# A change to a kernel

A Trainium2 kernel in raw Bass. Each change is traced through the code before it is run; then its result is given, and at the end why.

## The inputs

From the reference program:

~~~python
kernel_name = 'mk_decoder_preln_d1_seqx_r4_4c4cb6'
~~~

The reference program's inputs, by name, type and shape:

~~~text
x: float32 [4, 512, 512]
ctx_2048: float32 [4, 64, 512]
itok_Sx4_0_63: int32 [512, 4]
L0_attn_Wq: float32 [512, 1536]
L0_attn_Wk: float32 [512, 1536]
L0_attn_Wv: float32 [512, 3072]
L0_attn_conv_q: float32 [1536, 4]
L0_attn_conv_k: float32 [1536, 4]
L0_attn_conv_v: float32 [3072, 4]
L0_attn_Wb: float32 [512, 16]
L0_attn_Wa: float32 [512, 16]
L0_attn_A_log: float32 [16]
L0_attn_dt_bias: float32 [16]
L0_attn_Wg: float32 [512, 3072]
L0_attn_norm_weight: float32 [192]
L0_attn_Wo: float32 [3072, 512]
L0_xattn_desc_router: float32 [64, 512]
L0_xattn_W_q: float32 [512, 512]
L0_xattn_b_q: float32 [512]
L0_ffn_gate_w: float32 [2048, 512]
L0_ffn_gate_b: float32 [2048]
L0_ffn_val_w: float32 [2048, 512]
L0_ffn_val_b: float32 [2048]
L0_ffn_out_w: float32 [512, 2048]
L0_ffn_out_b: float32 [512]
~~~

## The kernel

This version passes the check below. Parts that the changes do not touch are left out, as marked.

~~~python
from contextlib import ExitStack
import numpy as np
import concourse.bass as bass
from concourse import mybir
P = 128
F32 = mybir.dt.float32
F16 = mybir.dt.float16
BF16 = mybir.dt.bfloat16
I32 = mybir.dt.int32
U32 = mybir.dt.uint32
ALU = mybir.AluOpType
ACT = mybir.ActivationFunctionType
AXX = mybir.AxisListType.X
ds = bass.ds
B, T, D = 4, 512, 512
H, DK, DV = 16, 96, 192
KC = D // P
NT = B * T // P
CH = T // P
HB = P // 2
LV = 6
QKV = 2 * DK + DV
NS = H * CH
# ... lines 24 to 26 left out
SH, SW = 64.0, 1024.0
SHW = SH * SW
LN_EPS, EPS = 1e-5, 1e-6
SO = 4.0
# ... lines 31 to 41 left out
C_NU = 3 * P
# ... lines 43 to 68 left out
def over(ap, axis, n):
    a = ap.unsqueeze(axis)
    shape = list(a.shape)
    shape[axis] = n
    return a.broadcast_to(shape)
DELTA_SIGNALS = """par_in st_a_in st_g_in st_o_in wa_high wg_high
    const_ready wa_ready wg_ready wide_ready wo_ready
    proj_done tap0_done tail_done corr_ready conv_done tanh_done silu_done tok_done tok_read ss_done kappa_done V_ready
    Gm_ready dif_done E_ready Em_ready key_done Dn_ready qk_done LT_ready PT_ready
# ... lines 78 to 84 stand in the diff
        return ctx.enter_context(nc.sbuf_tensor("d_" + name, shape, dt))
# ... lines 86 to 93 stand in the diff
        "mhalf": sb("mhalf", [P, B]),
        "XTb": sb("XTb", [N_BLOCK, C_B * C_B]),
        "Y16": sb("Y16", [P, B, 2, C_B]),
        "Y32": sb("Y32", [P, B, HB // 2]),
# ... lines 98 to 106 stand in the diff
TILE_ORDER = ((2, 3, 0, 1), (2, 3, 0, 1), (2, 3, 0, 1), (3, 0, 1, 2))
ON_SCALAR = ((2, 3), (2, 3), (2, 3), (2,))
ON_VECTOR = ((0, 1), (0, 1), (0, 1), (3, 0, 1))
def turned(b, p):
# ... lines 111 to 118 stand in the diff
        def sb(name, shape, dt=F32):
            return ctx.enter_context(nc.sbuf_tensor("n_" + name, shape, dt))
        def sem(name):
            return ctx.enter_context(nc.semaphore("n_" + name))
# ... lines 123 to 125 left out
        half = sb("half", [P, CH])
# ... lines 127 to 148 left out
        par_in = sem("par_in")
# ... lines 150 to 165 left out
        def _(sp):
# ... lines 167 to 172 left out
            sp.dma_start(wab[:, :, H:], io["L0_attn_Wb"].rearrange("(k p) h -> p k h", p=P)).then_inc(par_in, 16)
            sp.dma_start(dtb[:, :], io["L0_attn_dt_bias"].partition_broadcast(P)).then_inc(par_in, 16)
            sp.dma_start(alog[:, :], io["L0_attn_A_log"].partition_broadcast(P)).then_inc(par_in, 16)
# ... lines 176 to 184 stand in the diff
            sp.dma_start(cw[DK:P, :, 0, :], cv[0:v0]).then_inc(s["par_in"], 16)
            sp.dma_start(cw[:, :, 1, :], cv[v0:v1]).then_inc(s["par_in"], 16)
            sp.dma_start(cw[0:DK, :, 2, :], ck).then_inc(s["par_in"], 16)
# ... lines 188 to 194 left out
        def _(pool):
# ... lines 196 to 204 left out
            nc.gpsimd.memset(phalf[:, :], 0.5).then_inc(s["const_ready"], 1)
            nc.gpsimd.memset(mone[:, :], -1.0).then_inc(s["const_ready"], 1)
            nc.gpsimd.memset(XT[:, :, :], 0.0).then_inc(s["const_ready"], 1)
# ... lines 208 to 218 stand in the diff
            scale(1)
            scale(2)
            pool.wait_ge(par_in, 64)
            nc.gpsimd.tensor_scalar(wab[:, :, :], wab[:, :, :], SW, None, ALU.mult).then_inc(g_small, 1)
            pool.wait_ge(g_small, 2)
            nc.gpsimd.tensor_copy(wabh[:, :, :], wab[:, :, :]).then_inc(g_small, 1)
# ... lines 225 to 231 stand in the diff
            nc.gpsimd.tensor_scalar(eb[:, :, :], eb[:, :, :], 1.0, None, ALU.add).then_inc(g_small, 1)
# ... lines 233 to 391 left out
    first, second = tiles["first"][c % 2], tiles["second"][c % 2]
# ... lines 393 to 427 left out
class Step:
    def __init__(self, n, k, u, project=True, turn=True, recur=True, output=True):
        self.n, self.k, self.c = n, k, u % CH
        self.cp = (u + 2) % CH
# ... lines 432 to 443 stand in the diff
    if 0 <= st.n < N_J // 2:
        return [2 * st.n + place]
    if TERN <= st.n < TERN + N_J // 2:
        return [N_J + 2 * (st.n - TERN) + place]
    return []
def stage_delta_rule(nc, io, keep):
# ... lines 450 to 457 stand in the diff
        def sem(name):
            return ctx.enter_context(nc.semaphore("d_" + name))
        st_a = st[:, 0:KC * QKV].rearrange("p (k n) -> p k n", k=KC)
# ... lines 461 to 467 stand in the diff
# ... lines 468 to 470 left out
        share = sb("share", [P, 3, B, 3])
# ... lines 472 to 476 left out
        Dn = sb("Dn", [P, B])
# ... lines 478 to 480 left out
# ... lines 481 to 487 stand in the diff
# ... lines 488 to 490 left out
        part = sb("part", [N_BLOCK, C_B * C_B // 4])
# ... lines 492 to 498 left out
        on = sb("on", [P, B, DV])
        junk = sb("junk", [P, B, DV])
        diag = junk[:, :, :].rearrange("p b v -> p (b v)")[:, 0:B * P].rearrange("p (b t) -> p b t", b=B)
# ... lines 502 to 509 stand in the diff
# ... lines 510 to 528 left out
        ident = cst[:, C_ID:C_ID + P]
        U = cst[:, C_U:C_U + P]
        held = keep["held"]
        def hold(eng, sem, value):
            eng.wait_ge(sem, value)
            if not isinstance(value, int):
                eng.sem_inc(held[str(eng.engine)], 1)
        def past(eng, name, value):
            if not isinstance(value, int):
                if eng.engine == nc.vector.engine:
                    eng.wait_ge(s[name], value)
                else:
                    hold(eng, s[name], value)
            elif value > 0:
                eng.wait_ge(s[name], value)
        @block.sync
        def _(sp):
# ... lines 546 to 555 left out
            sp.dma_start(bq[:, :], io["L0_xattn_b_q"].rearrange("(k p) -> p k", p=P), allow_slow_non_contiguous=True).then_inc(s["set_in"], 16)
            for e in range(KC):
                sp.dma_start(Wq[e], io["L0_xattn_W_q"][e * P:(e + 1) * P, :]).then_inc(s["set_in"], 16)
# ... lines 559 to 567 stand in the diff
# ... lines 568 to 572 left out
            def next_weights(i):
                if i:
                    past(sp, "fw_done", i if i <= N_J else 2 * i - N_J)
                if i > N_J:
                    j = i - 1 - N_J
                    sp.dma_start(tern_in[j // N_C][:, j % N_C, :], ft[:, :]).then_inc(tern_out, 16)
                if i < 2 * N_J:
                    sp.dma_start(fw[:, :], weight_chunk(i % N_J)).then_inc(s["fw_in"], 16)
# ... lines 581 to 588 left out
            def scatter(st):
                m = st.n + 1
                past(sp, "X_loaded", 64 * m)
                for at, tile, name, value, stored in ((1, XTb, "rec_done", 13 * m + 13, "XT_stored"), (0, Xb, "Xb_ready", m + 1, "X_stored")):
                    past(sp, name, value)
                    dst = img[at].rearrange("(q x) -> q x", q=N_BLOCK)[:, 0:C_B * HB].rearrange("q (r e) -> q r e", e=HB)[:, :, 0:C_B]
                    sp.dma_start(dst, tile[:, :].rearrange("q (r e) -> q r e", e=C_B)).then_inc(s[stored], 16)
                past(sp, "d_done", 2 * m)
                for which, stored in ((1, "XT_stored"), (0, "X_stored")):
                    past(sp, stored, 16 * m + 16)
                    for h in range(2):
                        hf, at = slice(h * HB, (h + 1) * HB), h * (HB // C_B) * I_STRIDE
                        tile = XT[hf, :, hf] if which else X[hf, h, :, :]
# ... lines 602 to 608 stand in the diff
# ... lines 609 to 612 left out
                if st.c == CH - 1 and st.k + 1 < H:
# ... lines 614 to 622 stand in the diff
        @block.gpsimd
        def _(pool):
# ... lines 625 to 628 left out
            def carry(st):
                m = st.n + 2
                past(pool, "tail_done", 3 * m)
                for back in (3, 2, 1):
# ... lines 633 to 639 left out
                    nc.gpsimd.tensor_tensor(corr[:, :, :, 0:back], corr[:, :, :, 0:back], share[:, :, :, 0:back], ALU.add).then_inc(s["corr_ready"], 1)
# ... lines 641 to 652 stand in the diff
                hold(pool, s["kappa_done"], 4 * m + 3)
                past(pool, "tok_read", B * m + B)
                past(pool, "d_done", 2 * m - 2)
# ... lines 656 to 667 stand in the diff
                if st.output:
                    past(pool, "ssq_done", B * n)
                    nc.gpsimd.tensor_scalar(ms[:, :], sso[:, :], NORM / DV, None, ALU.mult).then_inc(s["r_ready"], 1)
                    past(pool, "r_ready", 3 * n - 2)
                    nc.gpsimd.tensor_tensor(ms[:, :], ms[:, :], epsq[st.pm][:, :], ALU.add).then_inc(s["r_ready"], 1)
                    past(pool, "r_ready", 3 * n - 1)
                    past(pool, "on_ready", B * n - B)
                    nc.gpsimd.tensor_tensor(rn[:, :], ms[:, :], mhalf[:, :], ALU.pow).then_inc(s["r_ready"], 1)
# ... lines 676 to 690 left out
                        nc.gpsimd.tensor_copy(bqb[:, :, :], over(bq[:, :], 2, P)).then_inc(s["const_ready"], 1)
# ... lines 692 to 703 left out
                if st.turn:
                    values(m, st.pm)
# ... lines 706 to 721 stand in the diff
                if j == 0 and st.cp == 0 and part == 0:
# ... lines 723 to 725 left out
                terms = [(w, x, k) for w, x in ((0, hhi), (1, hhi), (0, hlo)) for k in range(KC)]
# ... lines 727 to 813 left out
            def gates(st, pair, tiles=(0, 1)):
                n = st.n
                if 0 in tiles:
# ... lines 817 to 823 stand in the diff
                    for e, (x, w, k) in enumerate(terms):
                        last = nc.tensor.matmul(bank[(4, 7)[pair]][:, i * DV:(i + 1) * DV], x[:, k, tile * P:(tile + 1) * P], wg[w][:, k, :],
# ... lines 826 to 828 left out
            def pair_of(st, done, pair, at, lhsT, rhs, rows=P, product=True):
# ... lines 830 to 832 left out
                for i in range(2):
# ... lines 834 to 871 stand in the diff
# ... lines 872 to 874 left out
            def set_scores(at):
                if at == 0:
                    past(pe, "tok_read", B * NS)
                    past(pe, "S_ready", B * NS)
# ... lines 879 to 885 stand in the diff
# ... lines 886 to 888 left out
            def step(st):
# ... lines 890 to 917 left out
                if not st.recur:
# ... lines 919 to 923 left out
                    if n == -1:
                        pe.wait_ge(s["set_in"], 96)
                        for d in range(KC):
# ... lines 927 to 933 stand in the diff
# ... lines 934 to 937 left out
                        for e in range(KC):
# ... lines 939 to 949 stand in the diff
# ... lines 950 to 994 left out
# ... lines 995 to 1019 stand in the diff
# ... lines 1020 to 1022 left out
# ... lines 1023 to 1028 stand in the diff
                if n == TERN - 1:
# ... lines 1030 to 1036 left out
        def _(a):
# ... lines 1038 to 1051 left out
            def high_a(h, q):
                a.wait_ge(s["st_a_in"], (h + 1) * 64)
                past(a, "proj_done", (h - 1) * 3 * CH)
                nc.scalar.activation(wa[q][0][:, :, :], st_a[:, :, :], ACT.Copy, scale=SW).then_inc(s["wa_high"], 1)
            def high_g(k):
# ... lines 1057 to 1067 stand in the diff
                    nc.scalar.activation(fw[:, :], fw[:, :], ACT.Abs, accum_out=fsum[:, i // N_C, i % N_C:i % N_C + 1]).then_inc(s["fw_done"], 1)
# ... lines 1069 to 1076 left out
            def tokens(st, i):
                m = st.n + 1
                past(a, "tok_done", B * m + i + 1)
                if i == 0:
                    past(a, "V_ready", m - 1)
                    past(a, "K2_ready", B * st.n)
                nc.scalar.activation(tok[st.pm][:, i, :], bank[2][:, 0:QKV], ACT.Copy).then_inc(s["tok_read"], 1)
            def step(st):
# ... lines 1085 to 1137 left out
                        a.sem_inc(s["qs_read"], 2)
# ... lines 1139 to 1151 left out
                def squares():
# ... lines 1153 to 1155 left out
                    for i in range(B):
                        if i % 2 == 0:
                            past(a, "O_ready", 2 * n + i // 2 + 1)
# ... lines 1159 to 1173 stand in the diff
                def heads(place):
                    if place == 0 and st.c == 0 and st.recur:
                        high_g(st.k)
# ... lines 1177 to 1183 stand in the diff
                    tanh(st, 0)
# ... lines 1185 to 1210 left out
                def copies(at):
                    for i in range(B):
                        a.wait_ge(ss_["xT_done"], B * at + i + 1)
                        if at:
                            a.wait_ge(ss_["sc_done"], B * (at - 1) + i + 1)
                        nc.scalar.activation(xT[i], bank[i % 2][:, :], ACT.Copy).then_inc(ss_["xT_ready"], 1)
                def exponential(at):
                    a.wait_ge(ss_["gap_ready"], at + 1)
                    nc.scalar.activation(chosen(at)["eg"], chosen(at)["gap"], ACT.Exp).then_inc(ss_["eg_ready"], 1)
# ... lines 1220 to 1224 left out
                P_, T_, R_, O_ = st.project, st.turn, st.recur, st.output
# ... lines 1226 to 1238 stand in the diff
            def low_a(h, q):
# ... lines 1240 to 1246 left out
            def conv(st, j, tap):
                q, t = 3 * (st.n + 2) + j, ORDER[j]
                if tap == 1:
                    v.wait_ge(s["tap0_done"], q + 1)
                else:
                    v.wait_ge(s["conv_done"], 4 * q + tap - 1)
                yy, pp = y[(st.p + j) % 2], bank[(st.p + j) % 2][:, :].rearrange("p (b t) -> p b t", b=B)
                nc.vector.scalar_tensor_tensor(out=yy[:, :, tap:], in0=pp[:, :, 0:P - tap], scalar=cw[:, ds(st.kp, 1), t, 3 - tap],
                                               in1=yy[:, :, tap:], op0=ALU.mult, op1=ALU.add)\
                    .then_inc(s["conv_done"], 2 if tap == 3 and st.cp == 0 else 1)
                if tap == 3 and st.cp:
                    v.wait_ge(s["conv_done"], 4 * q + 3)
                    v.wait_ge(s["corr_ready"], 5 * carried(st.n + 3))
                    nc.vector.tensor_tensor(yy[:, :, 0:3], yy[:, :, 0:3], corr[:, t, :, :], ALU.add).then_inc(s["conv_done"], 1)
# ... lines 1261 to 1275 left out
            def step(st):
# ... lines 1277 to 1343 left out
                        v.sem_inc(s["W_ready"], 2)
# ... lines 1345 to 1349 left out
                def gate_pair(pair):
                    v.wait_ge(s["gtanh_done"], 2 * n + pair + 1)
                    nc.vector.scalar_tensor_tensor(out=gate[:, 2 * pair:2 * pair + 2, :].rearrange("p b v -> p (b v)"), in0=thg[:, :],
                                                   scalar=1.0, in1=bank[(4, 7)[pair]][:, 0:2 * DV], op0=ALU.add, op1=ALU.mult).then_inc(s["gate_ready"], 1)
# ... lines 1354 to 1387 left out
                def gated():
# ... lines 1389 to 1392 left out
                    for i in range(B):
                        nc.vector.scalar_tensor_tensor(out=on[:, i, :], in0=O[:, i, :], scalar=rn[:, i:i + 1], in1=gate[:, i, :],
# ... lines 1395 to 1415 stand in the diff
                            v.wait_ge(s["stat"], B * at + i + 1)
                            nc.vector.bn_aggr(smv[:, i * CH + at, :], fw[:, i * 6:i * 6 + 6]).then_inc(s["aggr"], 1)
                P_, T_, R_, O_ = st.project, st.turn, st.recur, st.output
                def rec(i):
                    return T_, lambda: recursion(i)
# ... lines 1421 to 1470 left out
                def select(at):
                    if at == 0:
                        v.wait_ge(s["wo_ready"], 2 * H)
                    select_set(nc, v, ss_, at, bank[2][:, 0:B * NSET], set_rstd, cb, cst[:, C_IOTA:C_IOTA + NSET], chosen(at))
                def share(at):
                    set_share(nc, v, ss_, at, chosen(at)["eg"], chosen(at)["den"], w0)
# ... lines 1477 to 1479 left out
                if n == 0:
# ... lines 1481 to 1499 stand in the diff
    x_sb, cst, bank, ffn_mv, M, cb, smv, gam = (keep[k] for k in ("x", "cst", "bank", "ffn_mv", "M", "cb", "smv", "gam"))
    wgT, wvT, woT, grow, vb, ob = (keep[k] for k in ("wgT", "wvT", "woT", "grow", "vb", "ob"))
    NH, FB, HF = FF // P, FF // 512, FF // 2
    with ExitStack() as ctx:
        def sb(name, shape, dt=F32):
            return ctx.enter_context(nc.sbuf_tensor("s_" + name, shape, dt))
        def sem(name):
            return ctx.enter_context(nc.semaphore("s_" + name))
# ... lines 1508 to 1513 left out
        half = sb("half", [P, B])
# ... lines 1515 to 1522 left out
        first = [sb(f"first{q}", [P, B, NSET]) for q in range(2)]
# ... lines 1524 to 1530 left out
        rows = nc.dram_tensor("gate_rows", (3, FF), BF16).ap()
# ... lines 1532 to 1564 left out
        ident = cst[:, C_ID:C_ID + P]
        iota = cst[:, C_IOTA:C_IOTA + NSET]
        row = [i * CH + c for c in range(CH) for i in range(B)]
        def past(eng, sem, value):
            if value > 0:
                eng.wait_ge(sem, value)
# ... lines 1571 to 1708 left out
            def output(t):
                past(pe, ffn["out_ready"], t)
                for k in range(NH):
                    if k % 8 == 0:
                        pe.wait_ge(ffn["aqT_ready"], 2 * t + k // 8 + 1)
                    last = nc.tensor.matmul(bank[5][:, :], aqT[:, k, :], woT[:, k, :], start=(k == 0), stop=(k == NH - 1))
                last.then_inc(ffn["out_done"], 1)
# ... lines 1716 to 1736 left out
            def copies(c):
                for i in range(B):
                    a.wait_ge(s["xT_done"], B * c + i + 1)
                    nc.scalar.activation(xT[i][:, :, :].rearrange("p k t -> p (k t)"), bank[i][:, :], ACT.Copy).then_inc(s["xT_ready"], 1)
            def exponential(c):
                a.wait_ge(s["gap_ready"], c + 1)
                nc.scalar.activation(eg[:, c - 2, :], gap[:, c - 2, :], ACT.Exp).then_inc(s["eg_ready"], 1)
# ... lines 1744 to 1766 left out
            def silu(t, f):
                fsl = slice(f * 512, (f + 1) * 512)
                if f == 0:
                    a.wait_ge(ffn["fs_ready"], 2 * t + 2)
                    past(a, ffn["aq_ready"], 2 * (t - 1))
                a.wait_ge(ffn["gate_done"], t * FB + f + 1)
                nc.scalar.activation(zg[t % 2][:, fsl], bank[f % 2][:, :], ACT.Silu, scale=fs[t % 3][:, 0:1]).then_inc(ffn["silu_ready"], 1)
# ... lines 1774 to 1809 left out
            def select(c):
                select_set(nc, v, s, c, bank[4 + c][:, 0:B * NSET], rstd, cb, iota, chosen(c))
            def share(c):
                set_share(nc, v, s, c, eg[:, c - 2, :], den[:, c - 2, :], w0)
# ... lines 1814 to 1944 left out
        keep = {
            "x": ctx.enter_context(nc.sbuf_tensor("x", [P, NT, D], F32)),
            "cst": ctx.enter_context(nc.sbuf_tensor("cst", [P, C_ALL], F32)),
            "M": ctx.enter_context(nc.sbuf_tensor("M", [P, KC, NSET], F32)),
            "cb": ctx.enter_context(nc.sbuf_tensor("cb", [P, CH, NSET], F32)),
            "smv": ctx.enter_context(nc.sbuf_tensor("smv", [P, NT, 2], F32)),
            "gam": ctx.enter_context(nc.sbuf_tensor("gam", [P, N_W], F32)),
            "bank": [ctx.enter_context(nc.psum_tensor(f"bank{i}", [P, 512], F32)) for i in range(8)],
# ... lines 1953 to 1968 left out
            keep["delta"] = delta_tiles(nc, attn)
# ... lines 1970 to 1985 left out
    arrays, io = {}, {}
# ... lines 1987 to 1989 left out
        io[name] = nc.dram_tensor(f"in_{name}_dram", a.shape, _mybir.dt.from_np(a.dtype), kind="ExternalInput").ap()
# ... lines 1991 to 1998 left out
    io["cst"] = nc.dram_tensor("shape_constants", arrays["shape_constants"].shape, _mybir.dt.float32, kind="ExternalInput").ap()
# ... lines 2000 to 2003 left out
~~~

## The check

Each version is built for the chip and then run in the instruction-level simulator with its race detector on. The run must end, and the outputs must be finite and agree with the reference within bounds. A version can fail by a data race, a semaphore race, a deadlock, NaN or inf, wrong values, a read of memory that it has not written, or a refusal by the build. The simulator fills memory that was never written with NaN and refuses most reads of bytes that still belong to an earlier tile. The race detector takes semaphore waits and drains, with what follows from them, as order. Queue order serves between TensorE's matmuls and transposes, except in the row-tile case below; on another engine it does not order a compute instruction's write after an earlier compute instruction's read, whatever the distance. It also counts as data races, when nothing orders them, two engines on one PSUM bank and 32-partition quadrant, reads included; two matmuls from different row tiles of one tiling mode into one bank and quadrant; and two Pool instructions in which different Q7 cores both read or both write the same 16 partitions, the cores being counted from each operand's start partition. A wait on an engine's compute instruction covers its earlier compute instructions. Most reads of SBUF or PSUM bytes last written under another tensor's name are refused, padding included.

## Change 1, to the kernel above

~~~diff
--- before.py
+++ after.py
@@ -78,7 +78,7 @@
     L_moved rec_done Xb_ready X_stored XT_stored X_loaded block_in
     ks_done qs_done W_ready qs_read yps_done Y16_ready Y_ready xps_done X_ready x21_done XT_ready
     gate_done gtanh_done gate_ready d_done D_ready pd_done O_ready K2_ready su_done S_ready
-    ssq_done r_ready on_ready high_ready low_ready wo_high onT_done onT_ready wo_done x_added
+    ssq_done r_ready on_ready high_ready low_ready wo_high oh_out onT_in wo_done x_added
     fw_in fw_done fsum_ready fgam_done gam_ready stat aggr set_in set_done set_read""".split()
 def delta_tiles(nc, ctx):
     def sb(name, shape, dt=F32):
@@ -86,8 +86,8 @@
     return {
         "st": sb("st", [P, KC * DV + 2 * D]),
         "wa": [[sb(f"wa{q}{h}", [P, KC, QKV], F16) for h in "hl"] for q in range(2)],
-        "wo": [[sb(f"wo{q}{h}", [P, 2, D], F16) for h in "hl"] for q in range(2)],
-        "nw": sb("nw", [P, 2]),
+        "wo": [[sb(f"wo{q}{h}", [P, 3, D], F16) for h in "hl"] for q in range(2)],
+        "nw": sb("nw", [P, 3]),
         "cw": sb("cw", [P, H, 3, 4]),
         "mone": sb("mone", [P, B]),
         "phalf": sb("phalf", [P, B]),
@@ -98,9 +98,9 @@
         "YJ": sb("YJ", [P, B, HB]),
         "X": sb("X", [P, 2, B, HB]),
         "XT": sb("XT", [P, B, P]),
-        "idh": sb("idh", [P, P], F16),
         "GTh": sb("GTh", [P, P], F16),
         "nround": sb("nround", [P, 1]),
+        "oh": [nc.dram_tensor(f"normed{q}", (CH, P, B * 4 * DV), F16).ap() for q in range(2)],
         "img": [nc.dram_tensor(f"x_blocks{q}", (N_BLOCK * I_STRIDE,), F32).ap() for q in range(2)],
         "s": {name: ctx.enter_context(nc.semaphore("d_" + name)) for name in DELTA_SIGNALS},
     }
@@ -111,8 +111,8 @@
     return CH * b + TILE_ORDER[b].index(p) + 1
 def stage_norm_and_scalars(nc, io, keep):
     x_sb, hhi, hlo, sc, gh, cst, bank, cb = (keep[k] for k in ("x", "hhi", "hlo", "sc", "gh", "cst", "bank", "cb"))
-    st, wa, wo, nw, cw, mone, phalf, mhalf, XTb, Y16, Y32, YJ, X, XT, idh, GTh, nround, img, s = (keep["delta"][k] for k in (
-        "st", "wa", "wo", "nw", "cw", "mone", "phalf", "mhalf", "XTb", "Y16", "Y32", "YJ", "X", "XT", "idh", "GTh", "nround", "img", "s"))
+    st, wa, wo, nw, cw, mone, phalf, mhalf, XTb, Y16, Y32, YJ, X, XT, GTh, nround, oh, img, s = (keep["delta"][k] for k in (
+        "st", "wa", "wo", "nw", "cw", "mone", "phalf", "mhalf", "XTb", "Y16", "Y32", "YJ", "X", "XT", "GTh", "nround", "oh", "img", "s"))
     st_a = st[:, 0:KC * QKV].rearrange("p (k n) -> p k n", k=KC)
     ident = cst[:, C_ID:C_ID + P]
     with ExitStack() as ctx:
@@ -176,9 +176,10 @@
             for name, at, lo, n in (("Wq", Q_AT, 0, DK), ("Wv", V_AT, 0, VM), ("Wk", K_AT, 0, DK), ("Wv", VE_AT, VM, DV - VM)):
                 sp.dma_start(st_a[:, :, at:at + n], io["L0_attn_" + name].rearrange("(k p) n -> p k n", p=P)[:, :, lo:lo + n]).then_inc(s["st_a_in"], 16)
             nwt = io["L0_attn_norm_weight"].rearrange("(p one) -> p one", one=1)
-            sp.dma_start(nw[:, 0:1], nwt[0:P]).then_inc(s["par_in"], 16)
             for h in range(2):
-                sp.dma_start(nw[h * HB:(h + 1) * HB, 1:2], nwt[P:DV]).then_inc(s["par_in"], 16)
+                own, rest, rows = wo_rows(h)
+                sp.dma_start(nw[:, 2 * h:2 * h + 1], nwt[own:own + P]).then_inc(s["par_in"], 16)
+                sp.dma_start(nw[rows, 1:2], nwt[rest:rest + HB]).then_inc(s["par_in"], 16)
             cq, ck, cv = (io["L0_attn_conv_" + n].rearrange("(h c) k -> c h k", h=H) for n in "qkv")
             v0, v1 = P - DK, 2 * P - DK
             sp.dma_start(cw[0:DK, :, 0, :], cq).then_inc(s["par_in"], 16)
@@ -208,11 +209,9 @@
             nc.gpsimd.memset(YJ[:, :, :], 0.0).then_inc(s["const_ready"], 1)
             nc.gpsimd.memset(nround[:, :], -ROUND).then_inc(s["const_ready"], 1)
             pool.wait_ge(s["const_ready"], 6)
-            for e, tile in enumerate((X[HB:P, 0, :, :], wo[0][1][HB:P, 1, :], wo[1][1][HB:P, 1, :])):
-                nc.gpsimd.memset(tile, 0.0).then_inc(s["const_ready"], 1)
-                pool.wait_ge(s["const_ready"], 7 + e)
+            nc.gpsimd.memset(X[HB:P, 0, :, :], 0.0).then_inc(s["const_ready"], 1)
+            pool.wait_ge(s["const_ready"], 7)
             pool.wait_ge(cst_in, 32)
-            nc.gpsimd.tensor_copy(idh[:, :], ident).then_inc(s["const_ready"], 1)
             nc.gpsimd.tensor_copy(GTh[:, :], cst[:, C_GT:C_GT + P]).then_inc(s["const_ready"], 1)
             nc.gpsimd.tensor_copy(Y16[:, :, 1, :], over(cst[:, C_IO:C_IO + C_B], 1, B)).then_inc(s["const_ready"], 1)
             scale(0)
@@ -225,7 +224,7 @@
             pool.wait_ge(g_small, 3)
             nc.gpsimd.tensor_tensor(wabl[:, :, :], wab[:, :, :], wabh[:, :, :], ALU.subtract).then_inc(g_small, 1)
             scale(3)
-            pool.wait_ge(s["par_in"], 16 * 8)
+            pool.wait_ge(s["par_in"], 16 * 9)
             nc.gpsimd.tensor_scalar(cw[:, :, :, :], cw[:, :, :, :], 0.5 / SHW, None, ALU.mult).then_inc(s["const_ready"], 1)
             nc.gpsimd.tensor_scalar(nw[:, :], nw[:, :], SW, None, ALU.mult).then_inc(s["const_ready"], 1)
             pool.wait_ge(a_small, 2)
@@ -432,12 +431,31 @@
         self.kp = k + 1 if self.c >= CH - 2 else k
         self.p, self.pm = u % 2, (u + 1) % 2
         self.wp = ((u + 2) // CH) % 2
-        self.ws = self.wk = (u // CH) % 2
-        self.wn = ((u - 1) // CH) % 2
+        self.ws = (u // CH) % 2
         self.project, self.turn, self.recur, self.output = project, turn, recur, output
 def all_steps(body):
     for n in range(-2, NS + 1):
         body(Step(n, n // CH, n % (2 * CH) if n >= 0 else n, project=n + 2 < NS, turn=-1 <= n < NS - 1, recur=0 <= n < NS, output=n > 0))
+def wo_rows(k):
+    return (0, P, slice(0, HB)) if k % 2 == 0 else (HB, 0, slice(HB, P))
+N_PAIR = H // 2
+PER_PAIR = 2 * CH
+LAST = NS - CH + 1
+def units(n):
+    if n < 6 or n > NS:
+        return []
+    if n >= LAST:
+        first = (N_PAIR - 1) * PER_PAIR + 2 * (n - LAST)
+        return [first, first + 1]
+    return [n - 6, n - 5] if n == LAST - 1 else [n - 6]
+def added(n):
+    return max((2 * u + 2 for u in units(n)), default=0)
+def loads(n):
+    if n >= LAST:
+        return units(n)
+    return units(n + 1)[0:1] if n + 1 < LAST else []
+def stored_at(u):
+    return PER_PAIR * (u // PER_PAIR) + CH + 1 + u % PER_PAIR // 2
 def carried(m):
     return m - (m + CH - 1) // CH
 def done_jobs(st, place):
@@ -450,8 +468,8 @@
     x_sb, hhi, hlo, sc, gh, dec, cst, bank, gam, tern_in, tern_out, smv, M, cb = (keep[k] for k in (
         "x", "hhi", "hlo", "sc", "gh", "dec", "cst", "bank", "gam", "tern", "tern_out", "smv", "M", "cb"))
     wt, w0, set_var, set_rstd, ss_ = (keep[k] for k in ("wt", "w0", "set_var", "set_rstd", "set_s"))
-    st, wa, wo, nw, cw, mone, phalf, mhalf, XTb, Y16, Y32, YJ, X, XT, idh, GTh, nround, img, s = (keep["delta"][k] for k in (
-        "st", "wa", "wo", "nw", "cw", "mone", "phalf", "mhalf", "XTb", "Y16", "Y32", "YJ", "X", "XT", "idh", "GTh", "nround", "img", "s"))
+    st, wa, wo, nw, cw, mone, phalf, mhalf, XTb, Y16, Y32, YJ, X, XT, GTh, nround, oh, img, s = (keep["delta"][k] for k in (
+        "st", "wa", "wo", "nw", "cw", "mone", "phalf", "mhalf", "XTb", "Y16", "Y32", "YJ", "X", "XT", "GTh", "nround", "oh", "img", "s"))
     with ExitStack() as ctx:
         def sb(name, shape, dt=F32):
             return ctx.enter_context(nc.sbuf_tensor("d_" + name, shape, dt))
@@ -461,7 +479,7 @@
         st_g = st[:, 0:KC * DV].rearrange("p (k n) -> p k n", k=KC)
         st_o = st[:, KC * DV:].rearrange("p (i n) -> p i n", i=2)
         wg = [sb(f"wg{s}", [P, KC, DV], F16) for s in "hl"]
-        wide = sb("wide", [P, 2, D])
+        wide = sb("wide", [P, D])
         y = [sb(f"y{q}", [P, B, P]) for q in range(2)]
         th = sb("th", [P, B, P])
         qT = [sb(f"qT{q}", [P, B, P]) for q in range(CH)]
@@ -481,7 +499,6 @@
         V = [sb(f"V{q}", [P, B, DV]) for q in range(2)]
         Gm = sb("Gm", [P, 2, B, P], F16)
         E = sb("E", [P, B, P])
-        UB = sb("UB", [P, B, P])
         Em = [sb(f"Em{q}", [P, B, P]) for q in range(2)]
         LT = [sb(f"LT{q}", [P, B, P]) for q in range(2)]
         PT = sb("PT", [P, B, P])
@@ -502,8 +519,8 @@
         sso = sb("sso", [P, B])
         ms = sb("ms", [P, B])
         rn = sb("rn", [P, B])
-        ohl = sb("ohl", [P, B, 3, P], F16)
-        onT = sb("onT", [P, 3, B, P], F16)
+        ohl = sb("ohl", [P, B, 2, DV], F16)
+        onT = [sb(f"onT{q}", [P, 2 * 6, P], F16) for q in range(2)]
         ones = sb("ones", [P, P])
         fw = sb("fw", [P, D])
         ft = sb("ft", [P, D], BF16)
@@ -559,9 +576,9 @@
             def load_go(k):
                 hold(sp, s["wa_ready"], min(k + 2, H) if isinstance(k, int) else k + 2)
                 sp.dma_start(st_g, io["L0_attn_Wg"].rearrange("(k p) n -> p k n", p=P)[:, :, ds(k * DV, DV)]).then_inc(s["st_g_in"], 16)
-                sp.dma_start(st_o[:, 0, :], io["L0_attn_Wo"][ds(k * DV, P), :]).then_inc(s["st_o_in"], 16)
-                for h in range(2):
-                    sp.dma_start(st_o[h * HB:(h + 1) * HB, 1, :], io["L0_attn_Wo"][ds(k * DV + P, HB), :]).then_inc(s["st_o_in"], 16)
+                own, rest, part = wo_rows(k)
+                sp.dma_start(st_o[:, 0, :], io["L0_attn_Wo"][ds(k * DV + own, P), :]).then_inc(s["st_o_in"], 16)
+                sp.dma_start(st_o[part, 1, :], io["L0_attn_Wo"][ds(k * DV + rest, HB), :]).then_inc(s["st_o_in"], 16)
             rows = ring.rearrange("(b x) -> b x", b=B)[:, 0:P * P].rearrange("b (p e) -> p b e", p=P)
             blocks = ring.rearrange("(q x) -> q x", q=N_BLOCK)[:, 0:C_B * P].rearrange("q (r e) -> q r e", e=P)[:, :, 0:C_B]
             def weight_chunk(j):
@@ -602,7 +619,21 @@
                         src = img[which]
                         src = src.rearrange("(b x) -> b x", b=B)[:, at:at + HB * HB].rearrange("b (p e) -> p b e", p=HB)
                         sp.dma_start(tile, src).then_inc(s["X_loaded"], 16)
+            def store(n):
+                k, c = (n - 1) // CH, (n - 1) % CH
+                past(sp, "low_ready", n)
+                past(sp, "onT_in", 16 * PER_PAIR * (k // 2 - 1))
+                dst = oh[k // 2 % 2][c].rearrange("p (g h v) -> p g h v", h=2, v=DV)[:, :, k % 2, :]
+                sp.dma_start(dst, ohl[:, :, :, :].rearrange("p b l v -> p (b l) v")).then_inc(s["oh_out"], 16)
+            def load(u):
+                c, half = u % PER_PAIR // 2, u % 2
+                past(sp, "oh_out", 16 * stored_at(u))
+                past(sp, "wo_done", 2 * u - 2)
+                w = 2 * 6 * P
+                sp.dma_start_transpose(onT[u % 2][:, :, :], oh[u // PER_PAIR % 2][c][:, half * w:(half + 1) * w]).then_inc(s["onT_in"], 16)
             def step(st):
+                if st.n == LAST - 1:
+                    load(units(st.n)[1])
                 if st.n == -1:
                     gather(st)
                     scatter(st)
@@ -614,9 +645,15 @@
                     load_go(st.k + 1)
                 if st.turn:
                     gather(st)
-                    for place in range(2):
-                        for i in done_jobs(st, place):
-                            next_weights(i + 1)
+                    for i in done_jobs(st, 0):
+                        next_weights(i + 1)
+                if st.output:
+                    store(st.n)
+                    for u in loads(st.n):
+                        load(u)
+                if st.turn:
+                    for i in done_jobs(st, 1):
+                        next_weights(i + 1)
                     scatter(st)
             next_weights(0)
             all_steps(step)
@@ -641,12 +678,12 @@
             def key_decay(m, q):
                 hold(pool, s["Dn_ready"], 5 * m + 5)
                 past(pool, "Em_ready", m)
-                nc.gpsimd.tensor_tensor(UB[:, :, :], over(cst[:, C_NU:C_NU + P], 1, B), over(Dn[:, :], 2, P), ALU.mult).then_inc(s["kappa_done"], 1)
+                past(pool, "PT_ready", m - 1)
+                nc.gpsimd.tensor_tensor(Em[q][:, :, :], over(cst[:, C_NU:C_NU + P], 1, B), over(Dn[:, :], 2, P), ALU.mult).then_inc(s["kappa_done"], 1)
                 nc.gpsimd.tensor_scalar(sse[:, :], nsse[:, :], -1.0, None, ALU.mult).then_inc(s["kappa_done"], 1)
                 past(pool, "E_ready", m + 1)
                 hold(pool, s["kappa_done"], 4 * m + 2)
-                past(pool, "PT_ready", m - 1)
-                nc.gpsimd.tensor_tensor(Em[q][:, :, :], E[:, :, :], UB[:, :, :], ALU.mult).then_inc(s["Em_ready"], 1)
+                nc.gpsimd.tensor_tensor(Em[q][:, :, :], E[:, :, :], Em[q][:, :, :], ALU.mult).then_inc(s["Em_ready"], 1)
                 past(pool, "V_ready", m)
                 nc.gpsimd.tensor_tensor(kinv[:, :], sse[:, :], phalf[:, :], ALU.pow).then_inc(s["kappa_done"], 1)
             def values(m, q):
@@ -656,12 +693,13 @@
                 for at, lo, hi in ((V_AT, 0, VM), (VE_AT, VM, DV)):
                     last = nc.gpsimd.tensor_tensor(V[q][:, :, lo:hi], tok[q][:, :, at:at + hi - lo], over(kinv[:, :], 2, hi - lo), ALU.mult)
                 last.then_inc(s["V_ready"], 1)
-            def low_o(k, q):
+            def low_o(k):
+                high, low = wo[k // 2 % 2]
                 pool.wait_ge(s["wo_high"], 2 * k + 2)
-                for i, rows in enumerate((slice(0, P), slice(0, HB))):
-                    nc.gpsimd.tensor_scalar(wide[rows, i, :], st_o[rows, i, :], nw[rows, i:i + 1], None, ALU.mult).then_inc(s["wide_ready"], 1)
+                for i, (rows, w) in enumerate(((slice(0, P), k % 2 * 2), (wo_rows(k)[2], 1))):
+                    nc.gpsimd.tensor_scalar(wide[rows, :], st_o[rows, i, :], nw[rows, w:w + 1], None, ALU.mult).then_inc(s["wide_ready"], 1)
                     pool.wait_ge(s["wide_ready"], 2 * k + i + 1)
-                    nc.gpsimd.tensor_tensor(wo[q][1][rows, i, :], wide[rows, i, :], wo[q][0][rows, i, :], ALU.subtract).then_inc(s["wo_ready"], 1)
+                    nc.gpsimd.tensor_tensor(low[rows, w, :], wide[rows, :], high[rows, w, :], ALU.subtract).then_inc(s["wo_ready"], 1)
                     pool.wait_ge(s["wo_ready"], 2 * k + i + 1)
             def step(st):
                 n, m, c = st.n, st.n + 1, st.c
@@ -706,16 +744,16 @@
                     past(pool, "ss_done", B * m + B)
                     nc.gpsimd.tensor_scalar(epsq[st.pm][:, :], ss[:, :], EPS, EPS * DK * NORM, ALU.add, ALU.mult).then_inc(s["kappa_done"], 1)
                 if c == 0 and st.recur:
-                    low_o(st.k, st.wk)
+                    low_o(st.k)
                 if n == 0:
                     pool.wait_ge(s["set_read"], 3)
                     nc.gpsimd.tensor_scalar(sc[:, NEG, :, :], sc[:, EG, :, :], -1.0, None, ALU.mult).then_inc(s["const_ready"], 1)
             nc.gpsimd.memset(ones[:, :], 1.0).then_inc(s["const_ready"], 1)
-            hold(pool, s["const_ready"], 15)
+            hold(pool, s["const_ready"], 12)
             all_steps(step)
         @block.tensor
         def _(pe):
-            pe.wait_ge(s["const_ready"], 14)
+            pe.wait_ge(s["const_ready"], 11)
             def projection(st, j, part, parts):
                 m, t = st.n + 2, ORDER[j]
                 acc = bank[(st.p + j) % 2]
@@ -817,7 +855,8 @@
                     if st.c == 0 and pair == 0:
                         pe.wait_ge(s["wg_ready"], st.k + 1)
                     past(pe, "qs_read", B * n + 2 * pair + 2)
-                    past(pe, "x_added", B * n - 3 + pair)
+                    if pair and len(units(n)) == 2:
+                        past(pe, "x_added", added(n) - 1)
                 for i in tiles:
                     tile = (2 * pair + i) * CH + st.c
                     terms = [(x, w, k) for x, w in ((hhi, 0), (hhi, 1), (hlo, 0)) for k in range(KC)]
@@ -834,38 +873,31 @@
                     e = 2 * pair + i
                     last = nc.tensor.matmul(bank[at][0:rows, i * DV:(i + 1) * DV], lhsT(e), rhs(e), start=True, stop=True)
                 last.then_inc(s[done], 1)
-            def turn_output(st, part):
+            def output(st):
                 n = st.n
-                past(pe, "low_ready", n)
-                if part == 0 and st.turn:
-                    past(pe, "LT_ready", B * n + 2 * B)
-                if part == 1 and st.recur:
-                    past(pe, "W_ready", B * n + 4)
-                for e, g in enumerate(((0, 1), (2,))[part]):
-                    for i in range(B):
-                        last = nc.tensor.transpose(bank[6 - part][:, :].bitcast(F16)[:, (e * B + i) * P:(e * B + i + 1) * P],
-                                                   ohl[:, i, g, :], idh[:, :])
-                last.then_inc(s["onT_done"], 1)
-            def output(st, i):
-                n = st.n
-                if i == 0:
-                    past(pe, "onT_ready", 2 * n - 1)
-                    past(pe, "wo_ready", 2 * st.k + 2 if st.c else 2 * st.k)
-                if i < 2 and st.recur:
-                    past(pe, "qs_read", B * n + 2 * i + 2)
-                if i < 2 and not st.recur:
-                    past(pe, "gate_ready", 2 * n - 1 + i)
-                wh, wl = wo[st.wn]
-                terms = [(onT[:, 0, i, :], wh[:, 0, :]), (onT[:, 0, i, :], wl[:, 0, :]), (onT[:, 1, i, :], wh[:, 1, :]),
-                         (onT[:, 1, i, :], wl[:, 1, :]), (onT[:, 2, i, :], wh[:, 0, :])]
-                for e, (o, w) in enumerate(terms):
-                    if i == 0 and e == 4:
-                        past(pe, "onT_ready", 2 * n)
-                    last = nc.tensor.matmul(bank[(4, 7, 6, 5)[i]][:, :], o, w, start=(e == 0), stop=(e == len(terms) - 1))
-                last.then_inc(s["wo_done"], 1)
+                for e, u in enumerate(units(n)):
+                    past(pe, "onT_in", 16 * (u + 1))
+                    past(pe, "wo_ready", 4 * (u // PER_PAIR) + 4)
+                    wh, wl = wo[u // PER_PAIR % 2]
+                    for i in range(2):
+                        at = (6, 5, 7, 4)[2 * e + i]
+                        if at == 6 and st.turn:
+                            past(pe, "LT_ready", B * n + 2 * B)
+                        if at == 5 and st.recur:
+                            past(pe, "W_ready", B * n + 4)
+                        if at == 7:
+                            past(pe, *(("qs_read", B * n + 4) if st.recur else ("gate_ready", 2 * n)))
+                        if at == 4:
+                            past(pe, "gate_ready", 2 * n + 1 if st.recur else 2 * n)
+                        for w in range(3):
+                            high, low = onT[u % 2][:, 6 * i + w, :], onT[u % 2][:, 6 * i + 3 + w, :]
+                            nc.tensor.matmul(bank[at][:, :], high, wh[:, w, :], start=(w == 0), stop=False)
+                            nc.tensor.matmul(bank[at][:, :], high, wl[:, w, :], start=False, stop=False)
+                            last = nc.tensor.matmul(bank[at][:, :], low, wh[:, w, :], start=False, stop=(w == 2))
+                        last.then_inc(s["wo_done"], 1)
             def turn_x(at):
                 past(pe, "tail_done", 3 * NS)
-                past(pe, "x_added", B * (NS - 3 + at))
+                past(pe, "x_added", added(LAST + at))
                 for i in range(B):
                     if B * at + i > 1:
                         pe.wait_ge(ss_["xT_ready"], B * at + i - 1)
@@ -879,7 +911,7 @@
                 elif at == 1:
                     pe.wait_ge(ss_["scored"], B)
                 else:
-                    past(pe, "x_added", B * NS)
+                    past(pe, "x_added", added(NS))
                 for i in range(B):
                     pe.wait_ge(ss_["xT_ready"], B * at + i + 1)
                     for k in range(KC):
@@ -927,7 +959,7 @@
                             for e in range(KC):
                                 nc.tensor.matmul(bank[4][:, d * NSET:(d + 1) * NSET], Wq[e][:, d * P:(d + 1) * P], RT[:, e, :],
                                                  start=(e == 0), stop=(e == KC - 1))
-                        pe.wait_ge(s["const_ready"], 16)
+                        pe.wait_ge(s["const_ready"], 13)
                         for e in range(KC):
                             last = nc.tensor.matmul(bank[4][:, KC * NSET:(KC + 1) * NSET], bqb[:, e, :], RT[:, e, :], start=(e == 0), stop=(e == KC - 1))
                         last.then_inc(s["set_done"], 1)
@@ -939,11 +971,7 @@
                             last = nc.tensor.matmul(bank[4][:, (KC + 1) * NSET:(KC + 2) * NSET], ones[:, :], M[:, e, :], start=(e == 0), stop=(e == KC - 1))
                         last.then_inc(s["set_done"], 1)
                     proj(2)
-                    if st.output:
-                        turn_output(st, 0)
-                        turn_output(st, 1)
-                        for i in range(B):
-                            output(st, i)
+                    output(st)
                     if n == NS:
                         set_scores(2)
                     return
@@ -995,25 +1023,23 @@
                 turn(3)
                 if n == NS - 1:
                     turn_x(1)
-                if st.output:
-                    turn_output(st, 0)
-                    turn_output(st, 1)
                 for part in range(4 if c == 0 else 0, 6):
                     proj(2, part, 6)
-                if st.output:
-                    for i in range(B):
-                        output(st, i)
+                if len(units(n)) < 2:
+                    output(st)
                 if n == 0:
                     pe.wait_ge(s["set_read"], 4)
                 gates(st, 0)
+                if len(units(n)) == 2:
+                    output(st)
                 past(pe, "XT_ready", n + 1)
                 past(pe, "W_ready", B * n + 4)
-                past(pe, "x_added", B * n - 1)
+                past(pe, "x_added", added(n - 1) + 1 if units(n) else 0)
                 if st.turn:
                     past(pe, "LT_ready", B * n + 2 * B)
                 pair_of(st, "d_done", 0, 6, lambda i: XT[:, i, :], lambda i: V[st.p][:, i, :])
                 gates(st, 1, (0,))
-                past(pe, "x_added", B * n)
+                past(pe, "x_added", added(n - 1) + 2 if units(n) else 0)
                 pair_of(st, "d_done", 1, 5, lambda i: XT[:, i, :], lambda i: V[st.p][:, i, :])
                 gates(st, 1, (1,))
                 past(pe, "D_ready", 2 * n + 1)
@@ -1023,6 +1049,8 @@
                 if c < CH - 1:
                     past(pe, "gate_ready", 2 * n + 1)
                     past(pe, "K2_ready", B * n + B)
+                    if len(units(n)) == 2:
+                        past(pe, "x_added", added(n))
                 pair_of(st, "su_done", 0, 4, lambda i: K2[:, i, :], lambda i: Dl[:, i, :], rows=DK, product=c < CH - 1)
                 if st.turn:
                     past(pe, "tok_read", B * n + 2 * B)
@@ -1057,11 +1085,11 @@
                 a.wait_ge(s["st_g_in"], k * 16 + 16)
                 past(a, "gate_done", 2 * CH * k)
                 nc.scalar.activation(wg[0][:, :, :], st_g[:, :, :], ACT.Copy, scale=SW).then_inc(s["wg_high"], 1)
-            def high_o(k, q):
-                a.wait_ge(s["st_o_in"], k * 48 + 48)
-                past(a, "wo_done", B * CH * (k - 1))
-                for i in range(2):
-                    nc.scalar.activation(wo[q][0][:, i, :], st_o[:, i, :], ACT.Copy, scale=nw[:, i:i + 1]).then_inc(s["wo_high"], 1)
+            def high_o(k):
+                a.wait_ge(s["st_o_in"], k * 32 + 32)
+                past(a, "wo_done", 2 * PER_PAIR * (k // 2 - 1))
+                for i, (rows, w) in enumerate(((slice(0, P), k % 2 * 2), (wo_rows(k)[2], 1))):
+                    nc.scalar.activation(wo[k // 2 % 2][0][rows, w, :], st_o[rows, i, :], ACT.Copy, scale=nw[rows, w:w + 1]).then_inc(s["wo_high"], 1)
             def ternary(i):
                 a.wait_ge(s["fw_in"], 16 * (i + 1))
                 if i < N_J:
@@ -1159,15 +1187,8 @@
                         nc.scalar.activation(junk[:, i, :], O[:, i, :], ACT.Square, accum_out=sso[:, i:i + 1]).then_inc(s["ssq_done"], 1)
                 def high():
                     past(a, "on_ready", B * n)
-                    past(a, "onT_done", 2 * n - 2)
-                    nc.scalar.activation(ohl[:, :, :, :].rearrange("p b g t -> p b (g t)")[:, :, 0:DV], on[:, :, :],
-                                         ACT.Copy).then_inc(s["high_ready"], 1)
-                def read_onT(part):
-                    past(a, "onT_done", 2 * n - 1 + part)
-                    past(a, "wo_done", B * n - B)
-                    w = (2, 1)[part]
-                    nc.scalar.activation(onT[:, 2 * part:2 * part + w, :, :].rearrange("p g b t -> p (g b t)"),
-                                         bank[6 - part][:, :].bitcast(F16)[:, 0:w * B * P], ACT.Copy).then_inc(s["onT_ready"], 1)
+                    past(a, "oh_out", 16 * (n - 1))
+                    nc.scalar.activation(ohl[:, :, 0, :], on[:, :, :], ACT.Copy).then_inc(s["high_ready"], 1)
                 def jobs(place):
                     for i in done_jobs(st, place):
                         ternary(i)
@@ -1177,7 +1198,7 @@
                     if place == 2 and st.c == CH - 3 and st.recur and st.k + 2 < H:
                         high_a(st.k + 2, st.ws)
                     if place == 1 and st.c == CH - 1 and st.k + 1 < H:
-                        high_o(st.k + 1, 1 - st.wk)
+                        high_o(st.k + 1)
                 if n == -2:
                     tap0(st, 0)
                     tap0(st, 1)
@@ -1226,13 +1247,13 @@
                 for go, what in ((T_, lambda: jobs(0)), (T_, decay), (P_, lambda: tap0(st, 0)), (True, lambda: heads(0)), (R_, copy_x32), (T_, lambda: tokens(st, 0)),
                                  (R_, copy_y32), (P_, lambda: tanh(st, 0)), (R_, copy_x64), (T_, lambda: tokens(st, 1)), (O_, high), (P_, lambda: tap0(st, 1)),
                                  (R_, copy_yj), (R_, lambda: read_qs(0)), (T_, lambda: tokens(st, 2)), (R_, join), (R_, lambda: read_qs(1)),
-                                 (T_, lambda: tokens(st, 3)), (n == NS - 1, lambda: copies(1)), (O_, lambda: read_onT(0)), (O_, lambda: read_onT(1)), (n == NS, lambda: exponential(1)),
+                                 (T_, lambda: tokens(st, 3)), (n == NS - 1, lambda: copies(1)), (n == NS, lambda: exponential(1)),
                                  (P_, lambda: tanh(st, 1)), (P_, lambda: tap0(st, 2)), (True, lambda: heads(1)), (T_, lambda: jobs(1)), (T_, norms), (True, lambda: heads(2)), (R_, lambda: gate_tanh(0)),
                                  (R_, lambda: read_d(0)), (R_, lambda: read_d(1)), (T_, turn_block), (P_, lambda: tanh(st, 2)),
                                  (R_, lambda: gate_tanh(1)), (R_, squares)):
                     if go:
                         what()
-            a.wait_ge(s["const_ready"], 14)
+            a.wait_ge(s["const_ready"], 11)
             all_steps(step)
         @block.vector
         def _(v):
@@ -1395,21 +1416,20 @@
                                                        op0=ALU.mult, op1=ALU.mult).then_inc(s["on_ready"], 1)
                 def low():
                     v.wait_ge(s["high_ready"], n)
-                    past(v, "onT_done", 2 * n - 2)
-                    flat = ohl[:, :, :, :].rearrange("p b g t -> p b (g t)")
-                    nc.vector.tensor_tensor(ohl[:, :, 2, :], on[:, :, 0:P], ohl[:, :, 0, :], ALU.subtract)
-                    nc.vector.tensor_tensor(flat[:, :, DV:2 * P], on[:, :, P:DV], flat[:, :, P:DV], ALU.subtract).then_inc(s["low_ready"], 1)
+                    past(v, "oh_out", 16 * (n - 1))
+                    nc.vector.tensor_tensor(ohl[:, :, 1, :], on[:, :, :], ohl[:, :, 0, :], ALU.subtract).then_inc(s["low_ready"], 1)
                 def add_x(i):
-                    v.wait_ge(s["wo_done"], B * (n - 1) + i + 1)
-                    xs = x_sb[:, i * CH + (c - 1) % CH, :]
-                    nc.vector.scalar_tensor_tensor(out=xs, in0=bank[(4, 7, 6, 5)[i]][:, :], scalar=1.0 / (SO * SW), in1=xs,
+                    u = units(n)[i // 2]
+                    v.wait_ge(s["wo_done"], 2 * u + i % 2 + 1)
+                    xs = x_sb[:, (u % 2 * 2 + i % 2) * CH + u % PER_PAIR // 2, :]
+                    nc.vector.scalar_tensor_tensor(out=xs, in0=bank[(6, 5, 7, 4)[i]][:, :], scalar=1.0 / (SO * SW), in1=xs,
                                                    op0=ALU.mult, op1=ALU.add).then_inc(s["x_added"], 1)
                 def token_stats():
                     if n == NS - 2:
                         v.wait_ge(s["fw_done"], 3 * N_J)
                     for at in {NS - 2: (0, 1), NS - 1: (2,), NS: (3,)}[n]:
                         for i in range(B):
-                            v.wait_ge(s["x_added"], B * (NS - 4 + at) + i + 1)
+                            v.wait_ge(s["x_added"], added(LAST + at - 1) + i + 1)
                             past(v, "aggr", B * at)
                             nc.vector.bn_stats(fw[:, i * 6:i * 6 + 6], x_sb[:, i * CH + at, :]).then_inc(s["stat"], 1)
                         for i in range(B):
@@ -1481,19 +1501,20 @@
                     v.wait_ge(s["set_read"], 3)
                     y16()
                 if n == 1:
-                    v.wait_ge(s["const_ready"], 17)
+                    v.wait_ge(s["const_ready"], 14)
+                one, two = len(units(n)) > 0, len(units(n)) == 2
                 for go, what in ((T_, keyscale), (T_, masked), (R_ and n > 0, y16), (P_, lambda: conv(st, 0, 1)), (P_, lambda: conv(st, 0, 2)), (R_, products), (P_, lambda: conv(st, 0, 3)),
                                  (R_, lambda: w_pair(0)), (R_, lambda: w_pair(1)), (n == 0, set_mask), (True, lambda: lows(0)), (O_, gated), rec(0), rec(1),
                                  rec(2), rec(3), (P_, lambda: silu(st, 0)), (O_, low), (P_, lambda: conv(st, 1, 1)), (P_, lambda: conv(st, 1, 2)), rec(4),
                                  (P_, lambda: conv(st, 1, 3)), rec(5), rec(6), (True, lambda: lows(1)), (P_, lambda: silu(st, 1)), rec(7),
-                                 (O_, lambda: add_x(0)), rec(8), (O_, lambda: add_x(1)), (O_ and c == 0, lambda: add_x(2)), rec(9), (P_, lambda: conv(st, 2, 1)), rec(10),
-                                 (O_ and c > 0, lambda: add_x(2)), rec(11), (O_, lambda: add_x(3)), (n >= NS - 2, token_stats), (n == NS - 1, lambda: select(0)), (n == NS, lambda: share(1)), rec(12), (P_, lambda: conv(st, 2, 2)),
-                                 (R_, lambda: gate_pair(0)), (P_, lambda: conv(st, 2, 3)), (P_, lambda: silu(st, 2)),
+                                 (one, lambda: add_x(0)), rec(8), (one, lambda: add_x(1)), rec(9), (P_, lambda: conv(st, 2, 1)), rec(10),
+                                 (two and R_, lambda: gate_pair(0)), (two, lambda: add_x(2)), rec(11), (two, lambda: add_x(3)), (n >= NS - 2, token_stats), (n == NS - 1, lambda: select(0)), (n == NS, lambda: share(1)), rec(12), (P_, lambda: conv(st, 2, 2)),
+                                 (R_ and not two, lambda: gate_pair(0)), (P_, lambda: conv(st, 2, 3)), (P_, lambda: silu(st, 2)),
                                  (R_, lambda: out_pair(0)), (R_, lambda: out_pair(1)), (R_, state), (R_, lambda: gate_pair(1))):
                     if go:
                         what()
             nc.vector.memset(S[:, :, :], 0.0).then_inc(s["S_ready"], B)
-            v.wait_ge(s["const_ready"], 13)
+            v.wait_ge(s["const_ready"], 10)
             v.wait_ge(s["block_in"], 48)
             all_steps(step)
 def stage_sets_and_ffn(nc, io, keep):
~~~

### Trace

1. The hunks in order, without judgement:
- `DELTA_SIGNALS`: `onT_done onT_ready` become `oh_out onT_in`.
- Tiles: `wo` goes to 3 column groups and `nw` to 3 columns; `idh` goes; `oh` is two DRAM buffers.
- `par_in` has 9 transfers instead of 8; `const_ready` drops by 3.
- New `wo_rows`, `units`, `added`, `loads`, `stored_at`.
- `UB` goes and `wide` shrinks; `ohl` is [P,B,2,DV]; `onT` is two [P,12,P] tiles.
- `load_go` issues two Wo transfers; SP gains `store` and `load` (a DMA transpose).
- `key_decay` works in place in `Em[q]`; `low_o` and `high_o` use pair slots.
- PE `output` runs on pair units in banks 6, 5, 7, 4; the transposes on PE go.
- The `x_added` waits in gates, d and set scores are renumbered and su gains one; ACT loses `read_onT`; vector `low`, `add_x` and the step order change.

2. Space per partition: `wo` +4096, `wide` -2048, `UB` -2048, `idh` -256, `ohl` 0 (3072 both ways), `onT` +3072, `nw` +4. The net is +2820 bytes. The full total cannot be formed from the printed lines, and the growth is small.

3. `const_ready`: 6, X memset 7, GTh 8, Y16 9, cw 10, nw 11, ones 12, bqb 13, NEG 14. The waits 10, 11, 12, 13, 14 match. The removed zeroing covered `wo` low rows 64 to 127 of group 1. Are those now written? Odd k writes `wo_rows(k)[2]` = 64:128 in group 1, and `past(pe, "wo_ready", 4 * (u // PER_PAIR) + 4)` waits for both heads. Written first.

4. Weight layout: even k puts rows 0..127 in group 0 and 128..191 in group 1, partitions 0..63. Odd k puts rows 0..63 in group 1, partitions 64..127, and 64..191 in group 2. `nw` columns 0, 1, 2 follow the same split, with four transfers instead of three, hence 16 * 9. K is 384 in head order.

5. Slot reuse of `wo`: pair 2 overwrites pair 0, and `high_o(4)` waits `wo_done` 2*8*(2-1) = 16, which is units 0..7 at two each. Pool's `low` writes follow through `wo_high`. `wide` is reused only after `wo_ready` 2k+1. Ordered.

6. `Em[q]` now gets its first write before E is ready. The `PT_ready` m-1 wait moved up in front of that write, and `hold(pool, s["kappa_done"], 4 * m + 2)` orders the in-place product after it. `kappa_done` still counts two there. No old reader of `Em[q]` loses its wait.

7. Units: n=6 gives [0], n=7 [1], n=59 [53], n=60 [54,55], n=61 [56,57], n=64 [62,63]. `stored_at(0)` = 5, and step 5 stores before it loads. `stored_at(55)` = 56. `stored_at(56)` = 61, loaded in step 61 after `store(61)`. Unit 55 is loaded at the start of step 60. Every unit is loaded once, in order.

8. Addresses: a DRAM row is (b, l, h, v) = 4·2·2·192 = 3072 elements. A half is 1536 = 12 blocks of 128, so block 6i+w is high and 6i+3+w is low, as `output` indexes. The data is 2-byte, the destination is SBUF, the issuer is SP, and there is one stream, within the transpose rules. The exact output form the builder accepts is not printed.

9. `ohl`: `high` and `low` wait `oh_out` 16(n-1), so store n cannot start until store n-1 has landed. Each `oh_out` increment group is therefore alone in flight, and waits on it are exact.

10. Does `onT_in` have the same property? `load(u)` waits only `oh_out` for its source and `wo_done` 2u-2, that is unit u-2 multiplied, for slot u%2. PE waits `past(pe, "onT_in", 16 * (u + 1))`. At step 61 SP runs `for u in loads(st.n): load(u)` with 56 and 57. `load(56)` waits `oh_out` 976 and `wo_done` 110. `load(57)` waits `oh_out` 976 and `wo_done` 112, and 112 is unit 55. PE's wait for unit 55 is `onT_in` 896, which covers load 55 but not load 56. So 56 and 57 can be in flight together.

11. PE then waits 912 for unit 56. That value can be met by part of 56 and part of 57, since each transfer's engines post separate increments. The Trainium skill's DMA page says exactly this: with two DMAs in flight on one semaphore, a wait for the first's count can pass before the first has landed, and each in-flight slot needs its own semaphore. It also denies that one queue orders completion.

12. Is it reachable earlier? Load 0 is issued in step 5 and load 1 in step 6; load 1's printed waits are `oh_out` 80 and `wo_done` 0, the latter skipped. Before it, `store(6)` waits `low_ready` 6, and vector `low` in step 6 precedes `add_x` and needs nothing from unit 0. PE's wait of 16 for unit 0 is not behind load 1. `gather`'s body is left out, so this case is likely; step 61 is closed by printed lines alone, as nothing stands between the two loads but their own waits.

13. The old path had no such sharing: a PE transpose's increments arrive in order. Two other streams here, `fw_in` (behind `fw_done`) and `oh_out`, are serialized by consumption.

14. Banks: single units use 6 and 5 after `LT_ready` and `W_ready`, and the d pairs wait `added(n-1)+1` and `+2`. In double steps with `recur`, bank 7 waits `qs_read` and bank 4 waits `gate_ready` 2n+1 (in step 64 both wait `gate_ready` 2n); gates pair 1 waits `added(n)-1`, the bank 7 addition, and su waits `added(n)` where c < CH - 1. Vector runs `gate_pair(0)` before `add_x(2)`, so bank 4 has no cycle in the printed order.

15. Forecast: counts, layout and banks hold. The fault is two `onT` loads in flight on `onT_in` with an intermediate wait between their totals, certain by structure at step 61 and probably met at step 6. The same gap leaves PE's read of `onT` unordered, but the semaphore finding comes first. The remaining doubt is whether transposes on one queue are treated as completing in order.

Verdict before the run: it fails with a semaphore race (chance of passing: 24 in 100).

### Result

The version failed with a semaphore race.

~~~text
SemaphoreRace: PE (I-21215) waits for semaphore $189 d_onT_in >= 912, which can be met by SP (I-2572) (incremented it to 912) and also by SP (I-2575) (incremented it to 928): on hardware the wait may pass after either.
~~~

## Trying a fix

Steps 10 and 11 found it: I-2572 and I-2575 are `load(56)` and `load(57)`, whose increments reach 912 and 928, and PE's wait for 912 on `d_onT_in` is unit 56's. A repair must land each load before the next is issued; `load` itself covers every pair.

~~~diff
--- before.py
+++ after.py
@@ -630,4 +630,5 @@
                 past(sp, "oh_out", 16 * stored_at(u))
                 past(sp, "wo_done", 2 * u - 2)
+                past(sp, "onT_in", 16 * u)
                 w = 2 * 6 * P
                 sp.dma_start_transpose(onT[u % 2][:, :, :], oh[u // PER_PAIR % 2][c][:, half * w:(half + 1) * w]).then_inc(s["onT_in"], 16)
~~~

Before `load(u)` is issued, all u earlier loads have landed, so its increments follow those counted by PE's wait for 16 * u. This covers 56 with 57 and each later pair alike. No semaphore, memory or total changes. No deadlock is seen: an issued load waits for nothing later on SP. The main risk is a second fault the first hid, in the renumbered `x_added` waits, banks or values. Chance of passing: 77 in 100.

The patched version passed the check.

The run confirms that the added wait clears the reported race and that it hid no other fault that the check sees; the patched version was not run on a chip. The patch cures the fault but over-orders. "A repair must land each load before the next is issued" is false: one semaphore per `onT` slot, with the waits on `onT_in` recounted per slot, also serves by the same rule, since load u+2 waits for unit u. The overlap of two loads, such as 56 and 57, is given up.

## Why change 1 failed

The deciding rule is in the Trainium skill's DMA page: engines of one DMA post their increments separately, and one issuing queue does not order completion. Where the counted increments are a DMA's, an uncounted increment is safe only after the wait or after the counted increments. Before the change, PE transposes and ACT copies filled `onT`, with no DMA on that path. A chip is exposed too: PE could multiply an `onT` tile that has not fully landed (not run).

The trace in hindsight. The forecast was right; steps 10 and 11 decided it.

Steps 12 and 15 erred on place: "so this case is likely" and "probably met at step 6". The reported wait is unit 56's, not the wait for 16. Step 12 looked to `gather` and passed over the printed `scatter(5)`, which runs between loads 0 and 1. It issues its stores on SP after load 0 and then waits for them by `past(sp, stored, 16 * m + 16)`. So load 0 probably counts as done before load 1 is issued. No such wait stands between the later pair.

Step 15's doubt whether transposes on one queue count as completing in order is settled for the checker: it names two SP increments as rivals. The second fault named there, the unordered read of `onT`, has the same cause and is gone in the patched version.

To carry over. When a change double-buffers a DMA destination, check that the next DMA on the same semaphore is issued only after the consumer's wait for the previous one has passed, or after the previous one has landed; if neither holds, give each slot its own semaphore, or wait for the previous DMA to land and give up the overlap.
